# A change to a kernel

A Trainium2 kernel in Tile for eight cores. Each change is traced through the code before it is run; then its result is given, and at the end why.

## The inputs

From the reference program:

~~~python
kernel_name = 'mk_adaln_d1_jaxref_r8_9634cd'
~~~

The reference program's inputs, by name, type and shape, before any split over the cores:

~~~text
L0_attn_hidden_states: bfloat16 [4, 256, 256]
L0_attn_Wq: bfloat16 [256, 2048]
L0_attn_Wk: bfloat16 [256, 2048]
L0_attn_Wv: bfloat16 [256, 2048]
L0_attn_Wo: bfloat16 [2048, 256]
L0_ffn_w_gate: bfloat16 [1024, 256]
L0_ffn_w_up: bfloat16 [1024, 256]
L0_ffn_w_down: bfloat16 [256, 1024]
L0_c: bfloat16 [4, 256]
L0_wmod: bfloat16 [256, 1536]
~~~

## The kernel

This version passes the check below.

~~~python
import concourse.bass as bass
from concourse import mybir
from concourse.libnrt import (
    TRN2_NUM_CORES_PER_NODE,
    PhysicalAddress,
    get_dma_mask_from_physical,
    logical_to_physical_core_id,
)
BF = mybir.dt.bfloat16
F32 = mybir.dt.float32
U32 = mybir.dt.uint32
ALU = mybir.AluOpType
ACTF = mybir.ActivationFunctionType
AX = mybir.AxisListType
NEG = -1.0e30
ROOT_SCALE = 128.0 ** -0.25
EPS = 1e-5
ARMS = 4 * TRN2_NUM_CORES_PER_NODE
def input_shard_spec():
    pair = ("core_a", "core_b")
    return {
        "L0_attn_hidden_states": (pair, None, None),
        "L0_c": (pair, None),
        "L0_attn_Wq": (None, "hbm"),
        "L0_attn_Wk": (None, "hbm"),
        "L0_attn_Wv": (None, "hbm"),
        "L0_attn_Wo": ("hbm", None),
        "L0_ffn_w_gate": (pair + ("hbm",), None),
        "L0_ffn_w_up": (pair + ("hbm",), None),
        "L0_ffn_w_down": (None, pair + ("hbm",)),
    }
WARM, KEEP = 6, 4
ORDER = """Bp3 Bp1 Be3A Vp0 Be1A Bp0 Ve0D Bp7 Be0D Bp6 Be7A Sp00 Be6D Bp4 Bp5 X000 Be4A X100 Sp03 E000 Be5D Vp2 E100 Bp2
X003 Ve2A X103 Sp12 R00 Be2D Vp3 E003 N000G E103 Sp02 X012 N100G Vp1 X112 Ve3A X102 Fp E112 X002 Sp01 Tp00 R03
E102 Fe N003G Sp11 E002 Xo Te00 Mp Fs N103G X001 E012 R02 Mr Ms X101 N002G E001 Tp03 Mg Sp13 E101 N102G Te03 Gp
X013 Ve1A Op03 R01 Tp02 X113 Ge N001G Op00 X111 Sp10 E113 Te02 N101G X010 Oe00A H4 E013 Oe03D Tp01 X110 Wp00
E010 H0 Op02 R13 Te01 Wp03 E110 R12 N013G X011 Op01 Oe02A N112D R10 N113G Oe01A N012D Wp02 N010D E011 Tp12 N110D
H6 Wp01 E111 Te12 Tp13 H7 Pa Op12 R11 Te13 Tp10 Ps Oe12A H3 N011D Op13 N111D Te10 H2 Tp11 Oe13A Op10 Te11 H5
Wp13 Oe10A Op11 H1 Wp12 Oe11A Wp11 Rw rp Wp10 Rp D"""
def kernel(tc, ins, outs):
    nc = tc.nc
    x, c = ins["L0_attn_hidden_states"], ins["L0_c"]
    wq, wk, wv, wo = (ins["L0_attn_W" + k] for k in "qkvo")
    wg, wu, wd, wmod = ins["L0_ffn_w_gate"], ins["L0_ffn_w_up"], ins["L0_ffn_w_down"], ins["L0_wmod"]
    out = outs[0]
    PE, ACT, DVE, POOL = (mybir.EngineType.PE, mybir.EngineType.Activation, mybir.EngineType.DVE,
                          mybir.EngineType.Pool)
    with (
        tc.sbuf_pool(name="sb", bufs=1) as sb,
        tc.sbuf_pool(name="wk", bufs=8) as wkp,
        tc.psum_pool(name="ps3", bufs=3) as ps3,
        tc.psum_pool(name="ps", bufs=2) as ps,
        tc.psum_pool(name="ps1", bufs=1) as ps1,
    ):
        def psum(tag, shape, dt=F32):
            pool = {"acc": ps1, "proj": ps3}.get(tag, ps)
            return pool.tile(shape, dt, tag=tag, name=tag)
        xt = sb.tile([128, 2, 256], BF, name="xt")
        nc.sync.dma_start(out=xt[:], in_=x[:, :, :].rearrange("b (t p) d -> p (b t) d", p=128))
        cT = sb.tile([128, 2, 1], BF, name="cT")
        with nc.allow_non_contiguous_dma(reason="tiny"):
            nc.scalar.dma_start(out=cT[:], in_=c[:, :].rearrange("b (k p) -> p k b", p=128))
        nc.scalar.preload_act_table_set("natural_log_exp_and_others")
        wm = sb.tile([128, 2, 1536], BF, name="wm")
        wmv = wmod[:, :].rearrange("(k p) f -> p k f", p=128)
        wqs = sb.tile([128, 2, 1024], BF, name="wqs")
        wks = sb.tile([128, 2, 1024], BF, name="wks")
        wvs = sb.tile([128, 2, 1024], BF, name="wvs")
        wos = sb.tile([128, 8, 256], BF, name="wos")
        wgn = sb.tile([128, 256], BF, name="wgn")
        wun = sb.tile([128, 256], BF, name="wun")
        wdn = sb.tile([128, 2, 128], BF, name="wdn")
        def load_w(dst, src, hh):
            s = slice(512 * hh, 512 * hh + 512)
            nc.sync.dma_start(out=dst[:, :, s], in_=src[:, s].rearrange("(k p) f -> p k f", p=128))
        nc.sync.dma_start(out=wm[:, :, 0:512], in_=wmv[:, :, 0:512])
        load_w(wks, wk, 0)
        load_w(wqs, wq, 0)
        load_w(wvs, wv, 0)
        load_w(wks, wk, 1)
        load_w(wqs, wq, 1)
        nc.sync.dma_start(out=wm[:, :, 512:1536], in_=wmv[:, :, 512:1536])
        load_w(wvs, wv, 1)
        nc.sync.dma_start(out=wos[:], in_=wo[:, :].rearrange("(h p) f -> p h f", p=128))
        nc.sync.dma_start(out=wgn[:], in_=wg[:, :])
        nc.sync.dma_start(out=wun[:], in_=wu[:, :])
        nc.sync.dma_start(out=wdn[:], in_=wd[:, :].rearrange("(k p) f -> p k f", p=128))
        zer = sb.tile([128, 512], BF, name="zer")
        epst = sb.tile([128, 1], F32, name="epst")
        ident = sb.tile([128, 128], BF, name="ident")
        every = sb.tile([128, 8, 256], BF, name="every")
        part = sb.tile([128, 256], BF, name="part")
        recv = sb.tile([128, 8, 256], BF, name="recv")
        fin = sb.tile([128, 256], BF, name="fin")
        wmine = sb.tile([128, 768], BF, name="wmine")
        wall = sb.tile([128, 8, 768], BF, name="wall")
        st = sb.tile([128, 2, 6], F32, name="st")
        mv = sb.tile([128, 2, 2], F32, name="mv")
        rs = sb.tile([128, 2], F32, name="rs")
        xh = sb.tile([128, 2, 256], BF, name="xh")
        with tc.manual_schedule(engines={POOL}):
            nc.gpsimd.memset(ident[:].bitcast(U32), 0)
            nc.gpsimd.affine_select(out=ident[:], in_=ident[:], pattern=[[-1, 128]], compare_op=ALU.not_equal,
                                    fill=1.0, base=0, channel_multiplier=1)
            pid_p = nc.gpsimd.partition_id()
            half_p = nc.gpsimd.snap(pid_p % 2)
            nc.gpsimd.memset(every[:].rearrange("p r d -> p (r d)").bitcast(U32), 0)
        def ln_rstd(out, var, nm):
            lv = sb.tile([128, var.shape[1]], F32, name=nm)
            nc.scalar.activation(lv[:], var, ACTF.Ln, bias=epst[:])
            nc.scalar.activation(out, lv[:], ACTF.Exp, scale=-0.5)
        es = sb.tile([128, 2], F32, name="es")
        sl = sb.tile([128, 2], F32, name="sl")
        shl = sb.tile([128, 2, 2], BF, name="shl")
        def mod_matmuls(j0, n):
            mp = psum("pt", [128, n, 2])
            for j in range(n):
                for k in range(2):
                    nc.tensor.matmul(mp[:, j, :], wm[:, k, 128 * (j0 + j):128 * (j0 + j) + 128], shl[:, k, :],
                                     start=(k == 0), stop=(k == 1))
            return mp
        def modulate(dst, tps, m):
            nc.vector.tensor_scalar(dst[:, 0, :], tps[0][:], m[:, 2:3], m[:, 0:1], ALU.mult, ALU.add)
            nc.scalar.activation(dst[:, 1, :], tps[1][:], ACTF.Identity, bias=m[:, 1:2], scale=m[:, 3:4])
        with tc.collective(replica_groups=[list(range(8))], shared_outs=[wall[:], recv[:], every[:]], sems=3) as cc:
            hT = sb.tile([128, 2, 256], BF, name="hT")
            m1 = sb.tile([128, 4], F32, name="m1")
            warm = psum("s", [128, 512])
            with tc.manual_schedule(engines={PE, DVE}):
                nc.vector.memset(zer[:].bitcast(U32), 0)
                nc.vector.memset(epst[:], EPS)
                pid = nc.vector.partition_id()
                half = nc.vector.snap(pid % 2)
                half_t = nc.tensor.snap(nc.tensor.partition_id() % 2)
                own_t = nc.tensor.snap(half_t * 128)
                oth_t = nc.tensor.snap(128 - half_t * 128)
                peer = nc.vector.snap(nc.s_assert_within(
                    pid + 1 - half * 2, 0, 7,
                    skip_runtime_bounds_check_because="p^1 of a core index below 8 is below 8") * 256)
                for _ in range(WARM):
                    nc.tensor.matmul(warm[:], zer[:, 0:128], zer[:], start=True, stop=True)
                for t in range(2):
                    nc.vector.bn_stats(st[:, t, :], xt[:, t, :])
                nc.scalar.activation(es[:], cT[:, :, 0], ACTF.Exp, scale=-1.0)
                nc.vector.tensor_scalar(es[:], es[:], 1.0, None, ALU.add)
                nc.vector.bn_aggr(mv[:, 0, :], st[:, 0, :])
                nc.vector.reciprocal(es[:], es[:])
                nc.vector.bn_aggr(mv[:, 1, :], st[:, 1, :])
                ln_rstd(rs[:], mv[:, :, 1], "lv1")
                nc.vector.tensor_mul(sl[:], es[:], cT[:, :, 0])
                nc.vector.tensor_scalar(xh[:, 0, :], xt[:, 0, :], mv[:, 0, 0:1], None, ALU.subtract)
                nc.vector.tensor_copy(shl[:, :, 0], sl[:])
                nc.vector.tensor_scalar(xh[:, 1, :], xt[:, 1, :], mv[:, 1, 0:1], None, ALU.subtract)
                nc.vector.tensor_sub(shl[:, :, 1], sl[:], shl[:, :, 0])
                mp = mod_matmuls(0, 4)
                dg = sb.tile([128, 2, 128], BF, name="dg")
                for t in range(2):
                    nc.vector.tensor_scalar(dg[:, t, :], ident[:], rs[:, t:t + 1], None, ALU.mult)
                tps = []
                for k in range(2):
                    tp = psum("proj", [128, 256])
                    for t, at in ((0, oth_t), (1, own_t)):
                        nc.tensor.matmul(tp[:, bass.ds(at, 128)], xh[:, t, 128 * k:128 * k + 128], dg[:, t, :],
                                         start=True, stop=True)
                    tps.append(tp)
                nc.vector.tensor_reduce(m1[:], mp[:], AX.X, ALU.add)
                nc.vector.tensor_scalar(m1[:, 2:4], m1[:, 2:4], 1.0, None, ALU.add)
                modulate(hT, tps, m1)
            mask = sb.tile([128, 2, 256], BF, name="mask")
            maskq = sb.tile([128, 2, 256], BF, name="maskq")
            nc.gpsimd.memset(mask[:].rearrange("p a b -> p (a b)").bitcast(U32), 0)
            for t in range(2):
                m = mask[:, t, :]
                nc.gpsimd.affine_select(out=m, in_=m, pattern=[[-1, 256]], compare_op=ALU.is_ge, fill=NEG,
                                        base=31 + 128 * t, channel_multiplier=1)
                nc.gpsimd.affine_select(out=m, in_=m, pattern=[[1, 256]], compare_op=ALU.is_ge, fill=NEG,
                                        base=31 - 128 * t, channel_multiplier=-1)
                nc.gpsimd.memset(mask[:, t, 0:16], 0.0)
            nc.gpsimd.memset(mask[0:16, 0, :], 0.0)
            mflat = mask[:].rearrange("p a b -> p (a b)")
            for i in range(2):
                for j in range(2):
                    a0 = 256 * (1 - i) + 128 * (1 - j)
                    a1 = 256 * i + 128 * j
                    nc.gpsimd.tensor_copy(maskq[:, i, 128 * j:128 * j + 128],
                                          mflat[:, bass.ds(half_p * (a1 - a0) + a0, 128)])
            x_own = sb.tile([128, 256], BF, name="x_own")
            nc.gpsimd.tensor_copy(x_own[:], xt[:].rearrange("p t d -> p (t d)")[:, bass.ds(half_p * 256, 256)])
            qk = sb.tile([128, 8, 512], BF, name="qk")
            v = sb.tile([128, 2, 1024], BF, name="v")
            wog = sb.tile([128, 8, 256], BF, name="wog")
            wdg = sb.tile([128, 8, 256], BF, name="wdg")
            st_s, st_P, st_pT, st_oT = {}, {}, {}, {}
            acc = {}
            tiles = {}
            def evac(engine, dst, src, scale=None):
                if engine == "A":
                    if scale is None:
                        nc.scalar.copy(dst, src)
                    else:
                        nc.scalar.activation(dst, src, ACTF.Copy, scale=scale)
                elif scale is None:
                    nc.vector.tensor_copy(dst, src)
                else:
                    nc.vector.tensor_scalar(dst, src, scale, None, ALU.mult)
            def Bp(h):
                p = tiles["B", h] = psum("proj", [128, 512])
                cols = slice(128 * h, 128 * h + 128)
                for w, dst in ((wks, p[:, 256:512]), (wqs, p[:, 0:256])):
                    for k in range(2):
                        nc.tensor.matmul(dst, w[:, k, cols], hT[:, k, :], start=(k == 0), stop=(k == 1))
            def Be(h, engine):
                evac(engine, qk[:, h, :], tiles["B", h][:], ROOT_SCALE)
            def Vp(i):
                hh, t = divmod(i, 2)
                p = tiles["V", i] = psum("proj", [128, 512])
                for k in range(2):
                    nc.tensor.matmul(p[:], hT[:, k, 128 * t:128 * t + 128], wvs[:, k, 512 * hh:512 * hh + 512],
                                     start=(k == 0), stop=(k == 1))
            def Ve(i, engine):
                hh, t = divmod(i, 2)
                evac(engine, v[:, t, 512 * hh:512 * hh + 512], tiles["V", i][:])
            def Sp(ph, q):
                s = tiles["S", ph, q] = psum("s", [128, 2, 256])
                for j in range(2):
                    h = 2 * q + j
                    nc.tensor.matmul(s[:, j, :], qk[:, h, 128 * ph:128 * ph + 128], qk[:, h, 256:512],
                                     start=True, stop=True)
                for nm, shape, dt in (("nm", [128, 2], F32), ("sm", [128, 2], F32), ("ri", [128, 2], F32),
                                      ("neg", [128, 2, 256], F32),
                                      ("P", [128, 2, 256], BF), ("Pn", [128, 2, 256], BF)):
                    tiles[nm, ph, q] = wkp.tile(shape, dt, name=nm)
            def X(j, ph, q):
                nc.vector.tensor_tensor_reduce(tiles["neg", ph, q][:, j, :], tiles["S", ph, q][:, j, :],
                                               maskq[:, ph, :], -1.0, 3.0e38, ALU.add, ALU.min,
                                               tiles["nm", ph, q][:, j:j + 1])
            def E(j, ph, q):
                nc.scalar.activation(tiles["P", ph, q][:, j, :], tiles["neg", ph, q][:, j, :], ACTF.Exp,
                                     bias=tiles["nm", ph, q][:, j:j + 1], scale=-1.0,
                                     accum_out=tiles["sm", ph, q][:, j:j + 1])
            def R(ph, q):
                nc.vector.reciprocal(tiles["ri", ph, q][:], tiles["sm", ph, q][:])
            def N(j, ph, q, engine):
                P, Pn, ri = (tiles[nm, ph, q] for nm in ("P", "Pn", "ri"))
                if engine == "G":
                    nc.gpsimd.tensor_tensor(Pn[:, j, :], P[:, j, :], ri[:, j:j + 1].to_broadcast([128, 256]), ALU.mult)
                else:
                    nc.vector.tensor_scalar(Pn[:, j, :], P[:, j, :], ri[:, j:j + 1], None, ALU.mult)
            def Tp(ph, q):
                tp = tiles["T", ph, q] = psum("pt", [128, 2, 2, 128], BF)
                for j in range(2):
                    for k in range(2):
                        nc.tensor.transpose(tp[:, j, k, :], tiles["Pn", ph, q][:, j, 128 * k:128 * k + 128], ident[:])
            def Te(ph, q):
                pT = tiles["pT", ph, q] = wkp.tile([128, 2, 2, 128], BF, name="pT")
                nc.vector.tensor_copy(pT[:].bitcast(U32), tiles["T", ph, q][:].bitcast(U32))
            def Op(ph, q):
                o = tiles["O", ph, q] = psum("proj", [128, 2, 128])
                for j in range(2):
                    h = 2 * q + j
                    for k in range(2):
                        nc.tensor.matmul(o[:, j, :], v[:, k, 128 * h:128 * h + 128], tiles["pT", ph, q][:, j, k, :],
                                         start=(k == 0), stop=(k == 1))
            def Oe(ph, q, engine):
                oT = tiles["oT", ph, q] = wkp.tile([128, 2, 128], BF, name="oT")
                evac(engine, oT[:], tiles["O", ph, q][:])
            def Xo():
                acc[1] = psum("proj", [128, 1, 256])
                nc.tensor.matmul(acc[1][:, 0, :], ident[:], x_own[:], start=True, stop=False, skip_group_check=True)
            def Wp(ph, q, first=False, last=False):
                if ph == 0 and first:
                    acc[0] = psum("acc", [128, 1, 256])
                w = wog if ph else wos
                for j in range(2):
                    nc.tensor.matmul(acc[ph][:, 0, :], tiles["oT", ph, q][:, j, :], w[:, 2 * q + j, :],
                                     start=(ph == 0 and first and j == 0), stop=(last and j == 1),
                                     skip_group_check=True)
            def Pa():
                nc.vector.tensor_tensor(part[:], acc[0][:, 0, :], grow[:, 0:256], ALU.mult)
            def Ps():
                sent["part"] = cc.remote_dma_broadcast_einops(recv[:], part[:], remote_sem=cc.sems[1],
                                                              repeat="R p f -> S p R f")
            sent = {}
            msc = sb.tile([128, 4], F32, name="msc")
            grow = sb.tile([128, 512], BF, name="grow")
            gc = sb.tile([128, 2, 2, 1], BF, name="gc")
            m2 = sb.tile([128, 8], F32, name="m2")
            def Mp():
                tiles["M"] = mod_matmuls(4, 8)
            def Mr():
                nc.vector.tensor_reduce(m2[:], tiles["M"][:], AX.X, ALU.add)
            def Mg():
                g_in = m2[:].rearrange("p (a b) -> p a b", b=2)[:, 0:4:3, :]
                gt = sb.tile([128, 2, 2], F32, name="gt")
                gs = sb.tile([128, 2, 2], F32, name="gs")
                nc.vector.tensor_scalar(gt[:], g_in, 0.25, -0.25, ALU.max, ALU.add)
                nc.vector.tensor_scalar(gs[:], g_in, 0.0, 0.5, ALU.is_ge, ALU.mult)
                nc.vector.tensor_add(gt[:], gt[:], gs[:])
                nc.vector.scalar_tensor_tensor(gc[:, :, :, 0], g_in, -0.25, gt[:], ALU.min, ALU.add)
            def Ms():
                nc.gpsimd.tensor_copy(msc[:, 0:2], m2[:, 2:4])
                nc.gpsimd.tensor_scalar(msc[:, 2:4], m2[:, 4:6], 1.0, None, ALU.add)
            def Gp():
                gp = tiles["G"] = psum("pt", [128, 512])
                for i in range(4):
                    nc.tensor.matmul(gp[:, 128 * i:128 * i + 128], gc[:, i // 2, i % 2, :].to_broadcast([128, 128]),
                                     ident[:], start=True, stop=True)
            def Ge():
                nc.scalar.copy(grow[:], tiles["G"][:])
            def H(h):
                nc.gpsimd.tensor_tensor(wog[:, h, :], wos[:, h, :], grow[:, 0:256], ALU.mult)
            def Rw():
                cc.wait_inc(cc.sems[1], sent["part"], acquire=[recv[:]])
            def rp():
                tiles["rp"] = sb.tile([128, 256], BF, name="rp")
                nc.vector.tensor_copy(tiles["rp"][:], recv[:].rearrange("p r d -> p (r d)")[:, bass.ds(peer, 256)])
            def Rp(last=False):
                nc.tensor.matmul(acc[1][:, 0, :], ident[:], tiles["rp"][:], start=False, stop=last,
                                 skip_group_check=True)
            def Fp():
                tp = tiles["F"] = psum("pt", [128, 768], BF)
                for i, (src, k) in enumerate(((wgn, 0), (wgn, 1), (wun, 0), (wun, 1))):
                    nc.tensor.transpose(tp[:, 128 * i:128 * i + 128], src[:, 128 * k:128 * k + 128], ident[:])
                for k in range(2):
                    nc.tensor.transpose(tp[:, 512 + 128 * k:640 + 128 * k], wdn[:, k, :], ident[:])
            def Fe():
                nc.vector.tensor_copy(wmine[:].bitcast(U32), tiles["F"][:].bitcast(U32))
            def Fs():
                sent["w"] = cc.remote_dma_broadcast_einops(wall[:], wmine[:], remote_sem=cc.sems[0],
                                                           repeat="R p f -> S p R f")
            def D():
                cc.wait_inc(cc.sems[0], sent["w"], acquire=[wall[:]])
                for r in range(4):
                    nc.gpsimd.tensor_tensor(wdg[:, 2 * r:2 * r + 2, :], wall[:, 2 * r:2 * r + 2, 512:768],
                                            grow[:, None, 256:512].to_broadcast([128, 2, 256]), ALU.mult)
            stages = dict(Bp=Bp, Be=Be, Vp=Vp, Ve=Ve, Sp=Sp, X=X, E=E, R=R, N=N, Tp=Tp, Te=Te, Op=Op, Oe=Oe, Xo=Xo, Wp=Wp,
                          Pa=Pa, Ps=Ps, Mp=Mp, Mr=Mr, Mg=Mg, Ms=Ms, Gp=Gp, Ge=Ge, H=H, Rw=Rw, rp=rp, Rp=Rp, Fp=Fp, Fe=Fe,
                          Fs=Fs, D=D)
            order = ORDER.split()
            sums = ([i for i in order if i.startswith("Wp0")], [i for i in order if i.startswith("Wp1") or i == "Rp"])
            with tc.manual_schedule(engines={PE, POOL, DVE, ACT}):
                for item in order:
                    name = item.rstrip("ADG0123456789") or item
                    rest = item[len(name):]
                    args = [int(ch) if ch.isdigit() else ch for ch in rest]
                    kw = {}
                    if name == "Wp":
                        seq = sums[args[0]]
                        kw = dict(first=item == seq[0], last=item == seq[-1])
                    elif name == "Rp":
                        kw = dict(last=item == sums[1][-1])
                    stages[name](*args, **kw)
                x2 = acc[1]
                warm2 = psum("s", [128, 512])
                for _ in range(KEEP):
                    nc.tensor.matmul(warm2[:], zer[:, 0:128], zer[:], start=True, stop=True)
                st2 = sb.tile([128, 6], F32, name="st2")
                mv2 = sb.tile([128, 2], F32, name="mv2")
                rs2 = sb.tile([128, 1], F32, name="rs2")
                nc.vector.bn_stats(st2[:], x2[:, 0, :])
                nc.vector.bn_aggr(mv2[:], st2[:])
                ln_rstd(rs2[:], mv2[:, 1:2], "lv2")
                silu_first = sb.tile([128, 1], F32, name="silu_first")
                nc.scalar.activation(silu_first[:], rs2[:], ACTF.Silu)
                h2 = sb.tile([128, 256], BF, name="h2")
                nc.vector.tensor_scalar(h2[:], x2[:, 0, :], mv2[:, 0:1], None, ALU.subtract)
                dg2 = sb.tile([128, 128], BF, name="dg2")
                nc.vector.tensor_scalar(dg2[:], ident[:], rs2[:], None, ALU.mult)
                h2T = sb.tile([128, 2, 128], BF, name="h2T")
                tps = []
                for k in range(2):
                    tp = psum("pt", [128, 128])
                    nc.tensor.matmul(tp[:], h2[:, 128 * k:128 * k + 128], dg2[:], start=True, stop=True)
                    tps.append(tp)
                nc.tensor.matmul(warm2[:], zer[:, 0:128], zer[:], start=True, stop=True)
                for k in range(2):
                    nc.vector.tensor_scalar(h2T[:, k, :], tps[k][:], msc[:, 2 + k:3 + k], msc[:, k:k + 1],
                                            ALU.mult, ALU.add)
                gd = sb.tile([128, 8, 128], BF, name="gd")
                sgs = []
                def ffn_in(tag, q, off):
                    p = psum(tag, [128, 2, 128])
                    for i in range(2):
                        for k in range(2):
                            nc.tensor.matmul(p[:, i, :], wall[:, 2 * q + i, off + 128 * k:off + 128 * k + 128],
                                             h2T[:, k, :], start=(k == 0), stop=(k == 1))
                    return p
                def ffn_gate(q):
                    p = ffn_in("s", q, 0)
                    sg = wkp.tile([128, 2, 128], BF, name="sg")
                    nc.scalar.activation(sg[:], p[:], ACTF.Silu)
                    sgs.append(sg)
                def ffn_up(q):
                    p = ffn_in("proj" if q < 3 else "pt", q, 256)
                    nc.vector.tensor_tensor(gd[:, 2 * q:2 * q + 2, :], sgs[q][:], p[:], ALU.mult)
                for item in "g0 g1 u0 g2 u1 g3 u2 u3".split():
                    (ffn_gate if item[0] == "g" else ffn_up)(int(item[1]))
                for hb in range(8):
                    nc.tensor.matmul(x2[:, 0, :], gd[:, hb, :], wdg[:, hb, :], start=False, stop=(hb == 7),
                                     skip_group_check=True)
            nc.vector.tensor_copy(fin[:], x2[:, 0, :])
            for arm in tc.SwitchCoreId([POOL], n=ARMS):
                rank = arm.logical % 8
                src = int(arm) % TRN2_NUM_CORES_PER_NODE
                dst = logical_to_physical_core_id(arm.logical - rank, arm.node_id_4, trn_type="TRN2")
                pa = PhysicalAddress.from_phys(dst)
                engines = get_dma_mask_from_physical(src, dst)
                cc.remote_dma(every[:, rank, :], fin[:], remote_sem=cc.sems[2], pid=pa.pnc, routing_id=pa.rid,
                              dma_engine_mask=engines)
                if rank == 0:
                    total = sum(
                        bin(get_dma_mask_from_physical(
                            logical_to_physical_core_id(arm.logical + r, arm.node_id_4, trn_type="TRN2"), dst)).count("1")
                        for r in range(8))
                    cc.wait_inc(cc.sems[2], total, acquire=[every[:]])
        nc.sync.dma_start(out=out[:, :, :].flatten_outer_dims().rearrange("(r p) f -> p r f", r=8, p=128), in_=every[:])
~~~

## The check

Each version is built for the chip and then run in the instruction-level simulator with its race detector on. The run must end, and the outputs must be finite and agree with the reference within bounds. A version can fail by a data race, a semaphore race, a deadlock, NaN or inf, wrong values, a read of memory that it has not written, or a refusal by the build. The simulator fills memory that was never written with NaN and refuses most reads of bytes that still belong to an earlier tile. Tile gives a tile its slot at its first write; tiles of one tag take their slots in the order in which the code first writes them, while other ready work may be reordered; a deadlock over slots is found when the kernel is built. The race detector takes semaphore waits and drains, with what follows from them, as order. Queue order serves between TensorE's matmuls and transposes, except in the row-tile case below; on another engine it does not order a compute instruction's write after an earlier compute instruction's read, whatever the distance. It also counts as data races, when nothing orders them, two engines on one PSUM bank and 32-partition quadrant, reads included; two matmuls from different row tiles of one tiling mode into one bank and quadrant; and two Pool instructions in which different Q7 cores both read or both write the same 16 partitions, the cores being counted from each operand's start partition. A wait on an engine's compute instruction covers its earlier compute instructions. Most reads of SBUF or PSUM bytes last written under another tensor's name are refused, padding included.

## Change 1, to the kernel above

~~~diff
--- before.py
+++ after.py
@@ -30,13 +30,13 @@
         "L0_ffn_w_down": (None, pair + ("hbm",)),
     }
 WARM, KEEP = 6, 4
-ORDER = """Bp3 Bp1 Be3A Vp0 Be1A Bp0 Ve0D Bp7 Be0D Bp6 Be7A Sp00 Be6D Bp4 Bp5 X000 Be4A X100 Sp03 E000 Be5D Vp2 E100 Bp2
-X003 Ve2A X103 Sp12 R00 Be2D Vp3 E003 N000G E103 Sp02 X012 N100G Vp1 X112 Ve3A X102 Fp E112 X002 Sp01 Tp00 R03
-E102 Fe N003G Sp11 E002 Xo Te00 Mp Fs N103G X001 E012 R02 Mr Ms X101 N002G E001 Tp03 Mg Sp13 E101 N102G Te03 Gp
-X013 Ve1A Op03 R01 Tp02 X113 Ge N001G Op00 X111 Sp10 E113 Te02 N101G X010 Oe00A H4 E013 Oe03D Tp01 X110 Wp00
-E010 H0 Op02 R13 Te01 Wp03 E110 R12 N013G X011 Op01 Oe02A N112D R10 N113G Oe01A N012D Wp02 N010D E011 Tp12 N110D
-H6 Wp01 E111 Te12 Tp13 H7 Pa Op12 R11 Te13 Tp10 Ps Oe12A H3 N011D Op13 N111D Te10 H2 Tp11 Oe13A Op10 Te11 H5
-Wp13 Oe10A Op11 H1 Wp12 Oe11A Wp11 Rw rp Wp10 Rp D"""
+ORDER = """Bp2 Bp3 Be2A Bp1 Be3A Bp0 Be1A Sp01 Sp11 Be0A X001 Bp7 X111 Bp5 E001 X101 Sp10 E111 Be7D Sp00 Bp4 Be5A X000 E101
+Mp X100 X010 Be4A Vp2 Mr Ms Mg E010 Bp6 Ve2D E000 Gp Xo Sp02 R01 E100 X011 N101G Vp3 X102 Be6A X002 N001G Fp
+E102 R00 Ve3D N000G Sp03 E002 Vp1 Fe N100G Ge Vp0 X103 Ve1A Fs X003 H2 Tp00 Sp13 R02 E103 Te00 Tp01 N002G E003
+N102D Te01 H7 Ve0A Tp02 R03 X013 E011 N103G Te02 Op01 X113 Op00 E013 H6 N003D Sp12 R11 Oe00A X110 Tp03 N111G
+Oe01A X112 Wp00 E110 Op02 Te03 N011G Wp01 E113 X012 Op03 H3 R10 Oe02A Tp11 N110D Oe03A R13 Wp02 N010G Te11 E012
+Wp03 N113D Op11 E112 N013G Pa Tp10 Oe11A R12 Ps H0 Te10 Tp13 Wp11 N112D N012D Op10 H1 Te13 Tp12 Oe10A H4 Op13
+Te12 Wp10 Oe13A H5 Op12 Wp13 Oe12A Rw rp Wp12 Rp D"""
 def kernel(tc, ins, outs):
     nc = tc.nc
     x, c = ins["L0_attn_hidden_states"], ins["L0_c"]
~~~

### Trace

1. The diff has one hunk, the string `ORDER`. No tile, pool, shape, semaphore or stage body changes. The stage sequence on PE, ACT, DVE and POOL changes, since the loop `for item in order` sits in `with tc.manual_schedule(engines={PE, POOL, DVE, ACT})`. Touched through it: PSUM tags "s", "pt", "proj" and "acc", `wkp` tiles, `qk`, `v`, `wog`, `sums`, and the places of `Fs` and `Ps`.

2. Parsing. `name = item.rstrip("ADG0123456789") or item` gives "X" and [1, 1, 0] for `X110`, so j=1, ph=1, q=0. `D` strips to the empty string and falls back to "D". Each of the 8 pairs has its `Sp`, two `X`, two `E`, `R`, two `N`, `Tp`, `Te`, `Op`, `Oe` and `Wp`. The string is complete.

3. Are the score operands written first? `Sp` reads `qk[:, h, ...]` with h = 2q+j. `Sp01` and `Sp11` need heads 2 and 3: `Be2A` and `Be3A` precede. `Sp10` and `Sp00` need heads 0 and 1: `Be1A` and `Be0A` precede. `Sp02` needs `Be5A` and `Be4A`, both earlier. `Sp03` needs `Be7D` and `Be6A`, both earlier. Each producer stands before its reader.

4. Softmax chain. `R01` follows `E001` and `E101`; `R00` follows `E000` and `E100`; `R02` follows `E102` and `E002`; `R03` follows `E103` and `E003`; `R11` follows `E111` and `E011`; `R10` follows `E010` and `E110`; `R13` follows `E013` and `E113`; `R12` follows `E012` and `E112`. Every `N` follows its `R`, and every `Tp` follows both its `N` (the closest is `Tp02`, just after `N102D` on the previous items). No unwritten read arises here.

5. Values and output projections. `Op01` and `Op00` need V tiles 0 and 1: `Ve1A` and `Ve0A` precede. `Op02` needs `Ve2D` and `Ve3D`, which precede. `Wp11` reads `wog` heads 2 and 3: `H2` and `H3` precede. `Wp10` has `H0`, `H1`; `Wp13` has `H7`, `H6`; `Wp12` has `H4`, `H5`. `H` reads `grow`, written by `Ge` before `H2`. `Xo` with `start=True` precedes all `Wp1`. `sums[1]` becomes Wp11, Wp10, Wp13, Wp12, Rp, so `Rp` still stops the group. `acc[0]` opens at `Wp00` and closes at `Wp03`, and `Pa` comes after it.

6. Tag "proj", three slots. The two `tps` tiles are freed by `modulate`. Then B2, B3, B1 and B0 each find an evacuated slot: `Be2A` stands before `Bp1`, `Be3A` before `Bp0`, and `Be1A` and `Be0A` before `Bp7`. At `Bp4` only B7, already read by `Be7D`, and B5 are older. At `Vp3` the live set is B6, acc[1] and V3, exactly three. At `Vp0` it is acc[1], V1 and V0, again three. Op01/Op00, Op02/Op03, then Op11, Op10, Op13, Op12 singly, beside acc[1], never exceed three. This tag fits.

7. Tag "pt", two slots. M is freed by `Mr` before `Gp`; G and F are two at `Fp`; `Fe` and `Ge` precede `Tp00`. At `Tp01`, T00 has been read by `Te00`. `Te03` precedes `Tp11`, and `Te11` precedes `Tp10`. It fits.

8. Tag "s". `psum` maps it with `{"acc": ps1, "proj": ps3}.get(tag, ps)` to `ps`, made with `tc.psum_pool(name="ps", bufs=2)`. So two S tiles can be live. An S tile is last read by its second `X`, which has `tiles["S", ph, q][:, j, :]` as input. Run by hand:
 - `warm` has no reader after its matmuls and leaves early.
 - `Sp01` takes slot a, `Sp11` takes slot b.
 - `X001`, `X111`, `X101` run on DVE. S01 has both reads and frees slot a. S11 has had j=1 only.
 - `Sp10` takes slot a.
 - `Sp00` comes next on PE. S11 in slot b still waits for `X011`, and S10 in slot a still waits for `X010` and `X110`.

9. Can slot a or b be freed before `Sp00`? The DVE items from here read: `Be7D`, `X000`, `X100`, `X010`, `Mr`, `Mg`, `Ve2D`, `R01`, `X011`, and far later `X110` (after `Sp12`). `X000` reads S00, which is not written until `Sp00` has a slot. `X011`, which would free slot b, stands behind `X000` on DVE; `X110`, which would free slot a, stands behind it too. So PE holds at `Sp00` for `X011`, DVE holds at `X000` for `Sp00`, and `X011` lies behind `X000`. That is a cycle.

10. Could the scheduler lift `X011` above `X000`? `X011` needs only S11 and `maskq`, both available by then, so in a free schedule it could go first. But the block is `tc.manual_schedule(engines={PE, POOL, DVE, ACT})`, and DVE is in the set; the purpose of `ORDER` is to fix each engine's sequence. The builder's source for that call is not printed. VectorE's queue itself is strict FIFO, per the Trainium skill's page "TensorE: Matmul & The Clock Gate", so nothing at run time overtakes `X000`. The old string is consistent with a fixed order: it closes `X003` and `X103` before `Sp12`, and `X012`, `X112`, `X102` and `X002` before `Sp01`, never needing a third slot.

11. Does the order go on violating the limit? `Sp02` is also written before `X011`, with S10 open until `X110`; S00 is freed by then, but S11 and S10 are both still open, so `Sp02` too would have to wait for `X011`. The overcommitment is not a single slip that one swap of ready work plainly removes.

12. Remaining places. `wkp` has 8 buffers per tag and each softmax tag is used for 8 pairs, so no slot wait arises. `Fs` follows `Fe`, `Ps` follows `Pa`, `Rw` follows `Ps`, and `rp` follows `Rw`; the three semaphores keep their one sender type and one wait each. `Ms` follows `Mr`. No operand is new, so legality is unchanged.

13. Weighing. Data dependencies, "proj", "pt" and "wkp" all close. Tag "s" has two slots but needs three live tiles at `Sp00`, and the reader that would free one stands behind a reader of the very tile being allocated. Under the declared fixed order the cycle holds on every timing and is met at build, before any simulation. The remaining doubt is only how strictly `manual_schedule` keeps the DVE sequence. The forecast is a deadlock over the PSUM slots of tag "s".

Verdict before the run: it deadlocks (chance of passing: 4 in 100).

### Result

The version deadlocked.

~~~text
concourse.bass_interp.DeadlockException: Deadlock detected!
Tile s_319 (needed by I-320, InstMatmult from kernel.py::227) is waiting for a slot of tag 's' (without tag= or offset=, a tile's tag is its name) of pool 'ps' (bufs=2); all of that tag's slots are held by s_284, s_308.
If the tiles on a line above must be live at the same time, raise bufs= for their tag or give some of them another tag.
Core 0, ins I-321, InstMatmult from kernel.py::227 deadlocked waiting for instruction I-320, InstMatmult from kernel.py::227 to start in instruction I-321
Core 0, ins I-329, InstMatmult from kernel.py::211 deadlocked waiting for instruction I-321, InstMatmult from kernel.py::227 to start in instruction I-329
Core 0, ins I-330, InstMatmult from kernel.py::211 deadlocked waiting for instruction I-329, InstMatmult from kernel.py::211 to start in instruction I-330
Core 0, ins I-331, InstMatmult from kernel.py::211 deadlocked waiting for instruction I-330, InstMatmult from kernel.py::211 to start in instruction I-331
Core 0, ins I-334, InstCustomDveAnt from kernel.py::234 deadlocked waiting for instruction I-320, InstMatmult from kernel.py::227 to complete in instruction I-334
Core 0, ins I-334, InstCustomDveAnt from kernel.py::234 deadlocked waiting for instruction I-321, InstMatmult from kernel.py::227 to complete in instruction I-334
Core 0, ins I-337, InstMatmult from kernel.py::119 deadlocked waiting for instruction I-332, InstMatmult from kernel.py::211 to start in instruction I-337
Core 0, ins I-338, InstMatmult from kernel.py::119 deadlocked waiting for instruction I-337, InstMatmult from concourse/ke
~~~

## Trying a fix

Steps 8 and 9 found it: s_319 is the `Sp00` tile, s_284 that of `Sp11`, s_308 that of `Sp10`; I-334 is `X000`, waiting for I-320 and I-321. `X011` must precede `Sp00`. `X110` may stay: later score tiles then share the slots with S10 alone.

~~~diff
--- before.py
+++ after.py
@@ -31,6 +31,6 @@
     }
 WARM, KEEP = 6, 4
-ORDER = """Bp2 Bp3 Be2A Bp1 Be3A Bp0 Be1A Sp01 Sp11 Be0A X001 Bp7 X111 Bp5 E001 X101 Sp10 E111 Be7D Sp00 Bp4 Be5A X000 E101
-Mp X100 X010 Be4A Vp2 Mr Ms Mg E010 Bp6 Ve2D E000 Gp Xo Sp02 R01 E100 X011 N101G Vp3 X102 Be6A X002 N001G Fp
+ORDER = """Bp2 Bp3 Be2A Bp1 Be3A Bp0 Be1A Sp01 Sp11 Be0A X001 Bp7 X111 Bp5 E001 X101 Sp10 E111 Be7D X011 Sp00 Bp4 Be5A X000 E101
+Mp X100 X010 Be4A Vp2 Mr Ms Mg E010 Bp6 Ve2D E000 Gp Xo Sp02 R01 E100 N101G Vp3 X102 Be6A X002 N001G Fp
 E102 R00 Ve3D N000G Sp03 E002 Vp1 Fe N100G Ge Vp0 X103 Ve1A Fs X003 H2 Tp00 Sp13 R02 E103 Te00 Tp01 N002G E003
 N102D Te01 H7 Ve0A Tp02 R03 X013 E011 N103G Te02 Op01 X113 Op00 E013 H6 N003D Sp12 R11 Oe00A X110 Tp03 N111G
~~~

With `X011` ahead of `Sp00`, S11 closes and S00 takes its slot beside S10. S00 closes before `Sp02`, S02 before `Sp03`, S03 before `Sp13`, S13 before `Sp12`, so tag "s" never exceeds two. `E011` still follows `X011`. Counts for "proj" stay within three and for "pt" within two. The remaining risk is a race or a slot wait that the build stop kept hidden; none shows in the string. Chance of passing: 93 in 100.

The patched version passed the check.

The run confirms that one moved item clears the cycle and that no second fault lay behind it (not run on a chip). The patch cures the fault and keeps the rest of the new string; it gives up only the late place of `X011` on DVE, where it stood behind `X000` and the items up to `R01`. "`X011` must precede `Sp00`" is too strong: with `X010` and `X110` ahead of `Sp00`, S10 would free its slot instead. No other place needs mending.

## Why change 1 failed

A slot of tag "s" returns only when both `X` reads of its tile are done, so with `bufs=2` a third tile must not be asked for while the reads that would free a slot stand, on DVE, behind a reader of that third tile. The rule comes from the code and the message. Before the change every `Sp` was written with at most one older score tile still open; even `Sp10` came after `X013` and `X113`, with only S11 open.

On a chip. The build stops while the instructions are being ordered, so no program exists and nothing reaches a chip.

The trace in hindsight. Steps 8 and 9 decided it. The failing run settles step 10's doubt, left open by the unprinted `manual_schedule`: `X011` was not lifted above `X000`. Step 11 is false in "not a single slip that one swap of ready work plainly removes": in the patched version `X011` alone was moved, and it passed with S10 open until `X110`. Step 4's "the closest is `Tp02`, just after `N102D`" is false: three items lie between, and `Tp12` is equally near to `N012D`.

To carry over. When a fixed stage order over a tag with few slots is rewritten, list the live tiles at each new write, and check that the last reader freeing a slot does not stand, on its own engine, behind work that needs the waiting tile, directly or through another engine.
